# A change to a kernel

A Trainium2 kernel in raw Bass. Each change is traced through the code before it is run; then its result is given, and at the end why.

## The inputs

From the reference program:

~~~python
kernel_name = 'mk_metaformer_d2_conv_nhwc768_r4_6e9143'
~~~

The reference program's inputs, by name, type and shape:

~~~text
x: float32 [8, 16, 16, 192]
L0_conv_w_qkv: float32 [576, 192]
L0_conv_b_qkv: float32 [576]
L0_conv_w_proj: float32 [192, 192]
L0_conv_b_proj: float32 [192]
L0_ffn_Wg: float32 [32, 192]
L0_ffn_e_bias: float32 [32]
L0_ffn_W_gate_up: float32 [32, 192, 928]
L0_ffn_W_down: float32 [32, 464, 192]
L0_ffn_Wsg: float32 [192, 928]
L0_ffn_Wsu: float32 [192, 928]
L0_ffn_Wsd: float32 [928, 192]
L1_conv_Wq: float32 [192, 192]
L1_conv_bq: float32 [192]
L1_conv_Wk: float32 [192, 192]
L1_conv_bk: float32 [192]
L1_conv_Wv: float32 [192, 192]
L1_conv_bv: float32 [192]
L1_conv_Wo: float32 [192, 192]
L1_conv_bo: float32 [192]
L1_ffn_norm1_w: float32 [192]
L1_ffn_w_qkv: float32 [192, 288]
L1_ffn_w_out: float32 [192, 192]
L1_ffn_norm2_w: float32 [192]
L1_ffn_w_router: float32 [192, 16]
L1_ffn_w_gate_up: float32 [16, 192, 768]
L1_ffn_w_down: float32 [16, 384, 192]
~~~

## The kernel

This version passes the check below. Parts that the changes do not touch are left out, as marked.

~~~python
from contextlib import ExitStack
import numpy as np
import concourse.bass as bass
from concourse import mybir
P = 128
B, IMG, C = 8, 16, 192
NT = B * IMG * IMG // P
TOK = NT * P
NH, HD = 12, 16
WIN = 7
KC, KP, KH = 2, C // 2, C - P
E0, I0, IS0, TOP0, CAP = 32, 464, 928, 6, 48
# ... lines 13 to 17 left out
E1, FF, NKV = 16, 384, 3
REP = NH // NKV
DC1 = FF // P
NSORT = 2 * TOK // P + E1
KW0 = 11 * IMG
BIG = 3.0e38
NEG = -1.0e30
RING = 5
REG = TOK // P
NBLOCK = E1 * REG + 1
WRING = 8
TURN = 8
EARLY = 12
TOKC, FIRST, ROW1 = C + KH, C + KH + 1, C + KH + 2
# ... lines 32 to 35 left out
RALL = 33792
F32 = mybir.dt.float32
BF16 = mybir.dt.bfloat16
I32 = mybir.dt.int32
U32 = mybir.dt.uint32
ALU = mybir.AluOpType
ACT = mybir.ActivationFunctionType
AX = mybir.AxisListType.X
CF = {}
CB = {}
def _lay(table, items):
    at = 0
    for name, n in items:
        table[name] = (at, n)
        at += n
    return at
NCF = _lay(CF, [("ident", P), ("iota_slot", CAP), ("iota_tok", P), ("cos", 2 * HD), ("sin", 2 * HD),
                ("tiles", 16), ("sorted", NSORT), ("half", 2), ("neg", 6), ("back", 1), ("place", NT + 2), ("experts", E1), ("spread", P), ("regions", E1), ("limit", 2), ("upto", E1 * E1)])
NCB = _lay(CB, [("identb", P), ("tri", P), ("ones", P), ("mask_n", 4 * KW0), ("mask_w", 512),
                ("mask_c0", 512), ("mask_c1", 512), ("tokinfo", 6)])
def constants():
    f = np.zeros((P, NCF), np.float32)
    b = np.zeros((P, NCB), np.float32)
    p = np.arange(P)
    def put(arr, table, name, val):
        at, n = table[name]
        arr[:, at:at + n] = np.asarray(val, np.float32).reshape(P, n) if np.ndim(val) > 1 else val
    put(f, CF, "ident", np.eye(P))
    put(f, CF, "iota_slot", np.arange(CAP))
    put(f, CF, "iota_tok", np.arange(P))
    s = np.arange(2)[None, :, None] * P + p[:, None, None]
    inv = (1.0 / np.float32(10000.0) ** (np.arange(0, HD, 2, dtype=np.float32) / HD)).astype(np.float32)
    ang = (s.astype(np.float32) * inv[None, None, :]).astype(np.float32)
    put(f, CF, "cos", np.concatenate([np.cos(ang), np.cos(ang)], 2).reshape(P, -1))
    put(f, CF, "sin", np.concatenate([np.sin(ang), np.sin(ang)], 2).reshape(P, -1))
    put(f, CF, "tiles", np.arange(16) * P)
    put(f, CF, "sorted", np.arange(NSORT))
    put(f, CF, "half", np.stack([p < SLOT, p >= SLOT], 1))
    put(f, CF, "neg", np.repeat([-0.5, 1e-6, 1e-5], 2))
    put(f, CF, "back", -P)
    put(f, CF, "place", np.arange(NT + 2)[None, :] * P + p[:, None])
    put(f, CF, "experts", 1 + np.arange(E1))
    put(f, CF, "regions", TOK * np.arange(E1))
    put(f, CF, "limit", 2 * TOK + np.arange(2)[None, :] * P + p[:, None])
    e = np.arange(E1)
    put(f, CF, "upto", np.tile((e[None, :] <= e[:, None]).reshape(1, -1), (P, 1)))
    put(f, CF, "spread", (p[:, None] % 32 == HD) & (p[:, None] // 32 == p[None] // 32))
    put(b, CB, "identb", np.eye(P))
    put(b, CB, "tri", (p[:, None] < p[None, :]))
    put(b, CB, "ones", 1.0)
    start = np.clip(np.arange(IMG) - WIN // 2, 0, IMG - WIN)
    m = np.zeros((P, 2, 2, KW0))
    for t, k0 in ((0, 0), (1, 2 * P - KW0)):
        q, k = t * P + p, k0 + np.arange(KW0)
        qr, qc, kr, kc = q // IMG, q % IMG, k // IMG, k % IMG
        seen = ((kr[None] >= start[qr][:, None]) & (kr[None] < start[qr][:, None] + WIN)
                & (kc[None] >= start[qc][:, None]) & (kc[None] < start[qc][:, None] + WIN))
        m[:, t] = np.where(seen, 0.0, NEG)[:, None, :]
    put(b, CB, "mask_n", m.reshape(P, -1))
    w = np.where(p[:, None] // IMG == p[None] // IMG, 0.0, NEG)
    put(b, CB, "mask_w", np.tile(w, (1, 4)))
    c0 = np.where(p[:, None] >= p[None], 0.0, NEG)
    put(b, CB, "mask_c0", np.tile(c0, (1, 4)))
    k2 = np.arange(2 * P)
    put(b, CB, "mask_c1", np.tile(np.where(P + p[:, None] >= k2[None], 0.0, NEG), (1, 2)))
    put(b, CB, "tokinfo", np.stack([np.zeros(P), p, np.ones(P), np.ones(P), p, np.ones(P)], 1))
# ... lines 102 to 138 left out
def build(nc, d, out):
    ctx = ExitStack()
    with ctx:
        def sb(name, shape, dt=F32):
            return ctx.enter_context(nc.sbuf_tensor(name, shape, dt))
# ... lines 144 to 147 left out
        def cst(name):
            at, n = CF[name]
            return cf[:, at:at + n]
# ... lines 151 to 153 left out
        ident = cst("ident")
        x_all = sb("x_all", [P, NT, C])
        m_row = sb("m_row", [P, 2, ROW1])
        mask12_all = sb("mask12_all", [P, NT, 2, E1], BF16)
        before_all = sb("before_all", [P, NT + 1, E1], BF16)
        w12_all = sb("w12_all", [P, NT, 2])
# ... lines 160 to 168 left out
        R = sb("R", [P, RALL])
        low, high = [0], [RALL]
        def carve(words, at_end):
# ... lines 172 to 178 left out
            return R[:, start:start + words]
        ring = [carve(GUW0 + DNW0, False) for _ in range(2)]
        wsgu = carve(3 * IS0, False).rearrange("p (s f) -> p s f", s=3)
        wsd = carve(SC * C, False).rearrange("p (c f) -> p c f", c=SC)
        ring.append(R[:, low[0] - 3 * IS0 - SC * C:low[0]])
        def half(k):
# ... lines 185 to 198 left out
        ring.insert(2, R[:, high[0]:high[0] + GUW0 + DNW0])
# ... lines 200 to 208 left out
        ring.insert(3, R[:, high[0]:high[0] + GUW0 + DNW0])
# ... lines 210 to 215 left out
        def slot_row(j):
            at = rows_at[j // HP] + j % HP * ROW
            return R[:, at:at + ROW]
        def pair_w(j0, j1):
            at = rows_at[j0 // HP] + C + 2 * HP * (j0 // HP)
            return R[:, at:at + HP * (ROW + 2)].rearrange("p (j c) -> p j c", j=HP)[:, j0 % HP:(j1 - 1) % HP + 1, 0:2]
# ... lines 222 to 244 left out
        ids_i = sb("ids_i", [P, NPAIR], I32)
        ids_rel = sb("ids_rel", [P, NPAIR])
        scratch = sb("scratch", [P, 32])
        h_words = sb("h_words", [P, 2 * I0])
        h_sb = h_words[:, :].rearrange("p (r f) -> p r f", r=2)
        tmp = h_words[:, 0:2 * C].rearrange("p (t c) -> p t c", t=2)
        hTs_words = sb("hTs_words", [P, 2 * 4 * P])
        hTs = hTs_words[:, :].rearrange("p (r t) -> p r t", r=2)
        qk = hTs_words[:, 0:4 * NH * HD].rearrange("p (r e) -> p r e", e=HD)
        xs_words = sb("xs_words", [P, WRING * ROW1])
        xs = xs_words[:, 0:2 * C].rearrange("p (r c) -> p r c", r=2)
        xf = xs_words[:, :].rearrange("p (r c) -> p r c", r=WRING)
        qk_window = R[:, 0:4 * NH * HD].rearrange("p (r e) -> p r e", e=HD)
        at = 4 * NH * HD
# ... lines 259 to 264 stand in the diff
        xcT = R[:, at:at + KC * 2 * P].rearrange("p (k t) -> p k t", k=KC)[0:KP, :, :]
        at += KC * 2 * P
        mT = R[:, at:at + KC * 2 * P].rearrange("p (k t) -> p k t", k=KC)[0:KP, :, :]
        at += KC * 2 * P
        assert at <= low[0]
        comb_s = [w.bitcast(BF16).rearrange("p (t j k) -> p t j k", t=2, j=NPAIR)
                  for w in (hT_words, R[:, at:at + SC * 2 * P])]
        w1_ring = [R[:, at + j * W1:at + (j + 1) * W1] for j in range(WRING)]
        at += WRING * W1
        y_back = R[:, at:at + 2 * NT * C].rearrange("p (k n c) -> p k n c", k=2, n=NT)
        assert at + 2 * NT * C <= RALL - 4 * FF
        rope_c = xs_words[:, 0:15 * HD].rearrange("p (h e) -> p h e", e=HD)
        rope_s = sb("rope_s", [P, 15, HD])[:, :, :]
        v_causal = sb("v_causal", [P, 2, NKV, HV])
        xsT = sb("xsT", [P, 2, KC, P])
        wslot = sb("wslot", [P, NPAIR, 2])
        wsl = sb("wsl", [P, NPAIR])
        y_f = sb("y_f", [P, 2, C])
        counts = sb("counts", [P, 6, E1])
        cmp = sb("cmp", [P, E1, 16])
        cmp2 = sb("cmp2", [P, NSORT - EARLY, E1])
        cmp3 = sb("cmp3", [P, NSORT - EARLY, E1])
        slot_g = sb("slot_g", [P, 2, E1])
        slot_m = sb("slot_m", [P, 3, 2, E1])
        slots = sb("slots", [P, 3, 2])
        slots_i = sb("slots_i", [P, 2, 2], I32)
        tile_e = sb("tile_e", [P, NSORT - EARLY])
        tile_ei = sb("tile_ei", [P, NSORT], I32)
# ... lines 293 to 299 stand in the diff
        early = sb("early", [P, E1 + 2])
        ahead_by = sb("ahead_by", [P, E1])
        h1 = R[:, RALL - 4 * FF:RALL].rearrange("p (r f) -> p r f", r=4)
        BK = [ctx.enter_context(nc.psum_tensor(f"bank{j}", [P, 512], F32)) for j in range(8)]
        S0, S1, T0, T1, O0, O1, M0, M1 = BK
        PT, OB = [T0, T1], [O0, O1]
        LOGITS, RANKS = M1[:, 2 * C:2 * C + 2 * E1], M1[:, 2 * C + 2 * E1:2 * C + 4 * E1]
        TOTAL = M1[:, 2 * C + 4 * E1:2 * C + 5 * E1]
        def score_bank(a, u):
            return ((M0, S0, S1) if a is CAUSAL else (S0, S1, M0))[u % 3]
        POS, IDS = 2 * C, 2 * C + 2 * E0
        GU = [(S0, S1), (O0, O1)]
        GATE = [(T0, T1), (O0, O1), (S0, S1)]
        GP = SC // 2
        rows0 = nc.dram_tensor("rows0", [TOK, C + E0], F32)
        sorted_x = nc.dram_tensor("sorted_x", [(NBLOCK + 4) * P, ROW1], F32)
        token_y = nc.dram_tensor("token_y", [2 * TOK + 2 * P, C], F32)
        rows0_t = rows0[:, :].rearrange("(i t p) c -> i p t c", t=2, p=P)
        S = {}
        def s(name):
            if name not in S:
                S[name] = sem(name)
            return S[name]
        def per_image(a, name):
            return {"scores": a.n, "max": a.n, "exp": a.n, "pt": a.n, "pv": 2 * NB, "pta": a.by_act, "ptd": a.by_dve,
                    "read": 2, "norm": 2, "ot": 2, "den": 2, "qkT": 4 if a is CAUSAL else 6, "qkTa": 3,
                    "qkTd": 1 if a is CAUSAL else 3, "qkv": 2 if a is CAUSAL else 3,
                    "v": 0 if a is CAUSAL else 1}.get(name, 1)
        def psem(name, a=None):
            return s(f"causal_{name}" if a is CAUSAL and name in ("qkv", "read") else f"att_{name}")
        def count(a, name, i, k):
            if a is NEIGH or (a is CAUSAL and name in ("qkv", "read")):
                return i * per_image(a, name) + k
            if name in ("qkv", "read"):
                return i * per_image(a, name) + (B * per_image(NEIGH, name) + k)
            windows, causals = (i, max(0, i - 1)) if a is WINDOW else (min(i + 2, B), i)
            return (B * per_image(NEIGH, name) + windows * per_image(WINDOW, name)
                    + causals * per_image(CAUSAL, name) + k)
        def await_(eng, a, name, i, k):
            eng.wait_ge(psem(name, a), count(a, name, i, k))
        for n in ("cf_loaded", "cb_loaded", "x0_loaded", "x1_loaded", "x_loaded", "wqkv_loaded", "wproj_loaded", "router_loaded",
                  "shared_loaded", "wsd_loaded", "wc_loaded",
                  "wf_loaded", "row_stored", "set",
                  "a_var", "a_rstd", "a_xn", "a_tn", "a_xT", "a_xTc", "a_logits", "a_expl", "a_mask", "a_pos",
# ... lines 344 to 350 stand in the diff
            s(n)
        for j in range(NPAIR // 2):
            s(f"b_rows{j}")
        for j in range(2 * RING):
            s(f"ring{j}")
        for r in range(2):
            for n in ("b_gu", "b_silu", "b_h", "b_hT", "b_hTc"):
                s(f"{n}{r}")
        for j in range(WRING):
            s(f"f_loaded{j}")
        for n in ("qkv", "read", "parts", "v", "qkT", "qkTa", "qkTd", "scores", "max", "exp", "pt", "pta", "ptd", "pv",
                  "norm", "ot", "den", "oT", "oTc", "proj"):
            psem(n)
# ... lines 364 to 387 left out
        def piece_cols(pieces, width):
            order = sorted(range(len(pieces)), key=lambda c: -pieces[c][1])
# ... lines 390 to 403 left out
        def split_qk(a, i, link):
# ... lines 405 to 411 left out
            def first():
# ... lines 413 to 430 left out
            return [first,
# ... lines 432 to 445 left out
        def attention_pe(pe, a, i, extra={}):
# ... lines 447 to 529 left out
            for t in range(2):
                await_(pe, a, "norm", i, t + 1)
                for k in range(KC):
                    ins = nc.tensor.transpose(M0[0:KP, k * 256 + t * P:k * 256 + (t + 1) * P],
# ... lines 534 to 536 left out
        def projected(a, i):
            return M0 if a is CAUSAL or a is WINDOW and i == 0 else T0
# ... lines 539 to 584 left out
        def attention_act(act, a, i, before={}, last=lambda: None, turned=lambda: None):
# ... lines 586 to 613 left out
            nc.scalar.activation(xnT[:, :, :], M0[0:KP, :].rearrange("p (k t) -> p k t", k=KC), ACT.Copy)\
# ... lines 615 to 628 left out
        def transpose_rows(rows, first, second):
            nc.tensor.transpose(M0[:, first:first + P], rows[:, 0:P], ident)
            for k in range(2):
                ins = nc.tensor.matmul(M0[half(k), second:second + P], rows[:, P:C], ident, start=True, stop=True)
            return ins
        def rows_of(k, t):
            return slice(0, P) if k == 0 else half(t)
        def transpose_pair(pe, src, bank=M0):
# ... lines 637 to 641 left out
        def copy_pair(dst, bank=M0):
            return nc.scalar.activation(dst[:, :, :], bank[0:KP, :].rearrange("p (k t) -> p k t", k=KC), ACT.Copy)
        def qk_banks(a, i):
            return enumerate((M0, M1) if a is WINDOW and i == 1 else (S0, S1))
# ... lines 646 to 681 left out
        def turns(eng, n, body, first=0):
            with eng.Fori(first, n - 1) as i:
                body(i, True)
            body(n - 1, False)
        def tile_x(i, t):
            return x_all[:, bass.ds(2 * i + t, 1), :].rearrange("p a c -> p (a c)")
        def image_x(i):
            return x_all[:, bass.ds(2 * i, 2), :]
        def two(psum_cols):
            return psum_cols.rearrange("p (t c) -> p t c", t=2)
# ... lines 692 to 709 left out
        ty = [token_y[k * TOK:(k + 1) * TOK, :].rearrange("(n p) c -> p n c", p=P) for k in range(2)]
# ... lines 711 to 717 left out
        def _(sp):
# ... lines 719 to 730 left out
            sp.dma_start(x_all[:, 4:NT, :], x_d[:, 4:NT, :]).then_inc(s("x_loaded"), 16)
# ... lines 732 to 741 left out
            sp.wait_ge(s("set"), 1)
            sp.dma_start(sx[NBLOCK - 1], empty).then_inc(s("zeroed"), 16)
            with sp.Fori(0, B) as i:
                sp.wait_ge(s("a_row"), i + 1)
                sp.dma_start(rows0_t[bass.ds(i, 1), :, :, :].rearrange("a p t c -> (a p) t c"), row0)\
                    .then_inc(s("row_stored"), 16)
                sp.dma_start(sz[bass.ds(i, 1)].rearrange("a p n c -> (a p) n c"),
                             empty.unsqueeze(1).to_broadcast([P, E1 * REG // B, ROW1])).then_inc(s("zeroed"), 16)
# ... lines 750 to 754 left out
            for j0 in range(RING, NPAIR, 2):
# ... lines 756 to 759 left out
                for j in range(j0, last):
                    sp.wait_ge(s("b_y"), (j - RING) // 2 + 1)
# ... lines 762 to 764 left out
            def load_weights(t, j, ready=lambda: None):
                expert = sp.value_load(tile_ei[0:1, bass.ds(t, 1)], min_val=0, max_val=E1 - 1)
                ready()
                sp.dma_start(w1_ring[j], d["ffn1_w"][bass.ds(expert, 1)].rearrange("a p w -> (a p) w"))\
                    .then_inc(s(f"ring{j}"), 16)
            def load_rows(t, j, ready=lambda: None):
                block = sp.value_load(tile_bi[0:1, bass.ds(t, 1)], min_val=0, max_val=NBLOCK - 1)
                ready()
                sp.dma_start(xf[:, j, :], sx[bass.ds(block, 1)].rearrange("a p c -> (a p) c"))\
# ... lines 774 to 781 left out
            for t in range(2, WRING):
                load_rows(t, t)
            for t in range(4, WRING):
                load_weights(t, t)
            def rows_ahead(t, j):
                load_rows(t + WRING, j, lambda: (sp.wait_ge(s("f_xT"), t + 1), sp.wait_ge(s("f_place"), t + 1)))
            def weights_ahead(t, j):
                load_weights(t + WRING, j, lambda: sp.wait_ge(s("f_y"), t + 1))
            for t in range(EARLY - WRING):
                rows_ahead(t, t)
            for t in range(EARLY - WRING):
                weights_ahead(t, t)
            sp.wait_ge(s("e_tiles"), 2)
            sp.wait_ge(s("scattered"), 64 * B)
            for t in range(EARLY - WRING, WRING):
                rows_ahead(t, t)
            def f_body(n, more, j0=0):
                for j in range(j0, TURN, 2):
                    t = n * TURN + j
                    for r in range(2):
                        if more:
                            weights_ahead(t + r, j + r)
                    for r in (4, 5):
                        if more and (more != "last" or j + r < TURN):
                            rows_ahead(t + r, (j + r) % WRING)
            f_body(0, True, EARLY - WRING)
# ... lines 808 to 815 stand in the diff
                    sp.dma_start(y_back[:, k, n0:n1, :], ty[k][:, n0:n1, :]).then_inc(s(f"back{b}"), 16)
            o = out.rearrange("(n p) c -> p n c", p=P)
            for n in range(NT):
                sp.wait_ge(s("g_out"), n + 1)
                sp.dma_start(o[:, n, :], x_all[:, n, :]).then_inc(s("stored"), 16)
            sp.wait_ge(s("stored"), 16 * NT)
        @block.gpsimd
        def _(pool):
            def root(link, src, eps, dst=rstd):
                link(nc.gpsimd.tensor_tensor(dst[:, :], src, cst("neg")[:, eps:eps + 2], ALU.add))
                return nc.gpsimd.tensor_tensor(dst[:, :], dst[:, :], cst("neg")[:, 0:2], ALU.pow)
            pool.wait_ge(s("cf_loaded"), 16)
            link = Links(pool, s("a_pool"), 0, 0)
            def a_root(link, k, eps):
# ... lines 830 to 832 left out
            def a_body(i, more):
                link = Links(pool, s("a_pool"), i, 2)
                link.base = link.base + 1
                if more:
# ... lines 837 to 843 left out
            for j in range(NPAIR):
                pool.indirect_dma_start(out=slot_row(j), out_offset=None, in_=rows0[:, :],
                                        in_offset=bass.IndirectOffsetOnAxis(ids_i[:, j:j + 1], 0))\
# ... lines 847 to 859 left out
            def c_onehot(i, t):
                for j in range(NPAIR):
                    ins = nc.gpsimd.tensor_scalar(comb_s[i % 2][:, t, j, :], cst("iota_tok"), ids_rel[:, j:j + 1], None,
# ... lines 863 to 865 left out
                link(nc.gpsimd.tensor_tensor(ids_rel[:, :], ids_rel[:, :], cst("back").to_broadcast([P, NPAIR]),
                                             ALU.add))
            def c_scatter(m):
                pool.wait_ge(s("c_slots"), m + 1)
                for k in range(2):
                    for t in range(2):
                        pool.indirect_dma_start(out=sorted_x[:, :],
                                                out_offset=bass.IndirectOffsetOnAxis(slots_i[:, k, t:t + 1], 0),
                                                in_=m_row[:, t, :], in_offset=None).then_inc(s("scattered"), 16)
            for t in range(2):
                c_onehot(0, t)
            pool.wait_ge(s("b_y"), 6)
# ... lines 878 to 882 left out
            for i in range(-1, B):
                if i >= 1:
                    c_root("h", i - 1)
                if 0 <= i < B - 2:
                    w_root(i + 2)
                if i + 3 < B:
                    c_onehot(i + 3, 0)
                if i < 0:
                    c_onehot(i + 3, 1)
                if i + 1 < B:
                    c_root("ln", i + 1)
                    c_root("u", i + 1)
                if 0 <= i < B - 3:
                    c_onehot(i + 3, 1)
# ... lines 897 to 915 stand in the diff
                act.wait_ge(s("a_xT"), k)
                copy_pair(headT, S0).then_inc(s("a_xTc"), 1)
            a_head(0, 1)
            run(qk_copies_act(act, NEIGH, 0))
            def a_body(i, more):
                attention_act(act, NEIGH, i, last=lambda: a_head(i + 1, i + 2))
                act.wait_ge(s("a_tT"), i + 1)
                nc.scalar.activation(xnT_all[:, :, :], M0[:, :].rearrange("p (k t) -> p k t", k=KC), ACT.Copy)\
                    .then_inc(s("a_tTc"), 1)
                act.wait_ge(s("a_logits"), i + 1)
                nc.scalar.activation(expl[:, :, :], two(M1[:, 0:2 * E0]), ACT.Exp, scale=-1.0).then_inc(s("a_expl"), 1)
                for g in range(GP):
                    act.wait_ge(s("a_gu"), GP * i + g + 1)
# ... lines 929 to 932 left out
                nc.scalar.activation(scratch[:, 12:13], cst("neg")[:, 0:1], ACT.Exp)
                if more:
                    run(qk_copies_act(act, NEIGH, i + 1))
            turns(act, B, a_body)
            def b_rows(jj):
                act.wait_ge(s("b_xT"), jj + 1)
                nc.scalar.activation(xsT[:, :, :, :], M0[:, :].rearrange("p (r k t) -> p r k t", r=2, k=KC),
                                     ACT.Copy).then_inc(s("b_xTc"), 1)
            b_rows(0)
            def b_body(jj, more):
# ... lines 943 to 945 left out
                if more:
# ... lines 947 to 954 left out
            def c_head(m):
                act.wait_ge(s("c_xT"), m + 1)
                copy_pair(xcT, M0 if m else O0).then_inc(s("c_xTc"), 1)
# ... lines 958 to 1021 left out
            def f_rows(t, j):
                act.wait_ge(s("f_xT"), t + 1)
                nc.scalar.activation(xsT[:, j % 2, :, :], PT[j % 2][:, 0:2 * P].rearrange("p (k t) -> p k t", k=KC),
                                     ACT.Copy).then_inc(s("f_xTc"), 1)
            def f_silu(t, j):
                act.wait_ge(s("f_gu"), t + 1)
                nc.scalar.activation(h1[:, j % 4, :], GU[j % 2][0][:, 0:FF], ACT.Silu).then_inc(s("f_silu"), 1)
# ... lines 1029 to 1031 left out
            for t in range(2):
                f_silu(t, t)
# ... lines 1034 to 1037 left out
            def f_body(n, more):
                for j in range(0, TURN, 2):
                    t = n * TURN + j
                    for r in (2, 3):
                        if more or j + r < TURN:
                            f_silu(t + r, j + r)
                    for r in (4, 5):
                        if more or j + r < TURN:
                            f_rows(t + r, j + r)
            turns(act, NSORT // TURN, f_body)
        @block.vector
        def _(dve):
# ... lines 1050 to 1061 left out
            nc.vector.memset(m_row[:, :, :], 0.0)
            ahead = [("a_done", 1), ("row_stored", 16), ("b_yc", 1), ("f_yc", 2)]
            for n, (name, by) in enumerate(ahead):
                nc.vector.memset(scratch[:, 16 + n:17 + n], 0.0).then_inc(s(name), by)
            def a_norm(link, i, k):
                return (lambda: ln_stats(link, i, s("a_var")),
                        lambda: (dve.wait_ge(s("a_rstd"), k), ln_apply(xn, i).then_inc(s("a_xn"), 1)))
            link = Links(dve, s("a_link"), 0, A_FIRST)
            dve.wait_ge(s("cf_loaded"), 16)
            dve.wait_ge(s("x0_loaded"), 16)
            run(a_norm(link, 0, 1))
            dve.wait_ge(s("cb_loaded"), 16)
            nc.vector.tensor_copy(cb[:, :], y0_words[:, 0:NCB])
            nc.vector.tensor_copy(tokinfo[:, :, :], y0_words[:, CB["tokinfo"][0]:NCB].rearrange("p (t n) -> p t n", t=2))
            nc.vector.tensor_scalar(m_row[:, :, TOKC], cst("place")[:, 0:2], -2.0 * P, None, ALU.add)
            nc.vector.memset(empty, 0.0).then_inc(s("e_empty"), 1)
            dve.wait_ge(s("e_empty"), 1)
            nc.vector.tensor_copy(empty[:, TOKC:TOKC + 1], cst("place")[:, NT + 1:NT + 2]).then_inc(s("set"), 1)
            dve.wait_ge(s("wqkv_loaded"), 32)
            conv_qk_dve(dve, NEIGH, brow, 0)
            conv_v_dve(dve, NEIGH, brow, 0)
            run(split_qk(NEIGH, 0, link))
            link.end()
            dve.wait_ge(s("set"), 1)
            nc.vector.memset(onehot[0][:, :, :], 0.0)
            nc.vector.memset(onehot[1][:, :, :], 0.0)
            run(qk_copies_dve(dve, NEIGH, 0))
            dve.wait_ge(s("x1_loaded"), 16)
            def a_tail(link, i):
                dve.wait_ge(s("a_shared"), i + 1)
                link(nc.vector.tensor_tensor(image_x(i), image_x(i), two(M1[:, 0:2 * C]), ALU.add))
                dve.wait_ge(s("a_ids"), i + 1)
                link(nc.vector.tensor_tensor(ids_acc[:, :, :], ids_acc[:, :, :],
                                             M1[:, IDS:IDS + 3 * NPAIR].rearrange("p (j n) -> p j n", n=3), ALU.add))
                link(nc.vector.tensor_scalar(tokinfo[:, :, 0], tokinfo[:, :, 0], 2.0, None, ALU.add))
                nc.vector.memset(scratch[:, 15:16], 0.0).then_inc(s("a_done"), 1)
            def a_body(i, more, first=False):
                link = Links(dve, s("a_link"), i, LINKS["A"])
                link.base = link.base + (A_FIRST if first else A_FIRST - A_TAIL)
                between = {}
                if more:
# ... lines 1103 to 1107 left out
                if not first:
                    a_tail(link, i - 1)
                await_(dve, NEIGH, "proj", i, 1)
                link(nc.vector.tensor_tensor(image_x(i), image_x(i), two(T0[:, 0:2 * C]), ALU.add))
                ln_stats(link, i, s("a_var"))
                dve.wait_ge(s("a_rstd"), 2 * i + (3 if more else 2))
                dve.wait_ge(s("row_stored"), 16 * i + 16)
                ln_apply(row0, i).then_inc(s("a_tn"), 1)
                if more:
# ... lines 1117 to 1120 left out
                if first:
# ... lines 1122 to 1146 left out
                for g in range(GP):
# ... lines 1148 to 1150 left out
                    if g == 1:
                        dve.wait_ge(s("a_pos"), i + 1)
                        link(nc.vector.tensor_tensor(pos[:, :, :], two(M1[:, POS:POS + 2 * E0]), sig[:, :, :], ALU.add))
                    if g in (1, 2):
                        t = g - 1
                        nc.vector.tensor_tensor(onehot[t][:, :, 0:CAP],
                                                cst("iota_slot").unsqueeze(1).to_broadcast([P, E0, CAP]),
                                                pos[:, t, :].unsqueeze(2).to_broadcast([P, E0, CAP]), ALU.is_equal)\
                            .then_inc(s("a_onehot"), 1)
                if more:
# ... lines 1161 to 1163 left out
                if more and not first:
                    link.end()
            a_body(0, True, True)
            turns(dve, B, a_body, first=1)
# ... lines 1168 to 1178 left out
            nc.vector.tensor_tensor(x_all[:, 2 * B - 2:2 * B, :], x_all[:, 2 * B - 2:2 * B, :], two(M0[:, 0:2 * C]), ALU.add)\
                .then_inc(s("a_done"), 1)
            def slot_weights(j0, j1, n):
                for step, ins in enumerate((
                        lambda: nc.vector.tensor_tensor(wslot[:, j0:j1, :], pair_w(j0, j1),
                                                        cst("half").unsqueeze(1).to_broadcast([P, j1 - j0, 2]), ALU.mult),
# ... lines 1185 to 1188 left out
            def b_body(jj, more):
# ... lines 1190 to 1197 left out
                dve.wait_ge(s("b_y"), jj + 1)
                link(nc.vector.tensor_tensor(y_f[:, :, :], two(M1[:, 0:2 * C]),
                                             wsl[:, bass.ds(2 * jj, 2)].unsqueeze(2).to_broadcast([P, 2, C]), ALU.mult))
                def part(k):
                    return y0_all[:, bass.ds(2 * jj, 2), k, :]
                nc.vector.memset(scratch[:, 14:15], 0.0).then_inc(s("b_yc"), 1)
                link(nc.vector.tensor_copy(part(0), y_f[:, :, :]))
                link(nc.vector.tensor_tensor(y_f[:, :, :], y_f[:, :, :], part(0), ALU.subtract))
                link(nc.vector.tensor_copy(part(1), y_f[:, :, :]))
                link(nc.vector.tensor_tensor(part(2), y_f[:, :, :], part(1), ALU.subtract))
# ... lines 1208 to 1219 left out
            def combine(m):
                dve.wait_ge(s("c_comb"), 2 * m + 2)
                link(nc.vector.tensor_tensor(image_x(m), image_x(m), two((T1 if m == 1 else M1)[:, 0:2 * C]), ALU.add))
# ... lines 1223 to 1240 left out
            def causal_sums(m):
                await_(dve, CAUSAL, "proj", m, 1)
                link(nc.vector.tensor_tensor(image_u(m), image_u(m), two(M0[:, 0:2 * C]), ALU.add))
                u_ready()
                link(nc.vector.tensor_tensor(image_x(m), image_x(m), image_u(m), ALU.add))
            def m_rows(m):
                if m:
                    dve.wait_ge(s("scattered"), 64 * m)
                nc.vector.tensor_scalar(m_row[:, :, TOKC], m_row[:, :, TOKC], 2.0 * P, None, ALU.add)
                rms(1, "h", m, m_row, "c_mr")
            def rotate(m, t):
# ... lines 1252 to 1255 left out
                for wait, dst, tab in ((link.inc, rope_c, "cos"), (link, rope_s, "sin")):
                    wait(nc.vector.tensor_tensor(dst, raw, cst(tab)[:, t * HD:(t + 1) * HD].unsqueeze(1)
# ... lines 1258 to 1267 left out
            def highest_logit(i):
                dve.wait_ge(s("c_logits"), i + 1)
                nc.vector.tensor_reduce(wsum[:, :, 0], two(LOGITS), AX, ALU.max, negate=True)\
# ... lines 1271 to 1307 left out
            def sorted_rows(i):
# ... lines 1309 to 1311 left out
                link(nc.vector.tensor_tensor(slot_g[:, :, :], two(RANKS),
                                             cst("regions").unsqueeze(1).to_broadcast([P, 2, E1]), ALU.add))
                link.inc(nc.vector.tensor_tensor(slot_m[:, 0, :, :], slot_g[:, :, :], chosen(1), ALU.mult))
                link.inc(nc.vector.tensor_tensor(slot_m[:, 1, :, :], slot_g[:, :, :], chosen(0), ALU.mult))
                link(nc.vector.tensor_tensor(slot_m[:, 2, :, :], chosen(1),
                                             cst("experts").unsqueeze(1).to_broadcast([P, 2, E1]), ALU.mult))
                link(nc.vector.tensor_reduce(slots[:, :, :], slot_m[:, :, :, :], AX, ALU.add))
                link.inc(nc.vector.tensor_copy(m_row[:, :, C:TOKC], m_row[:, :, P:C]))
# ... lines 1320 to 1366 left out
            def c_causal(i):
                if i + 1 < B:
                    await_(dve, WINDOW, "proj", i + 1, 1)
                    link(nc.vector.tensor_tensor(image_x(i + 1), image_x(i + 1),
                                                 two(projected(WINDOW, i + 1)[:, 0:2 * C]), ALU.add))
# ... lines 1372 to 1411 left out
            def upto(dst, row):
                elink(nc.vector.tensor_tensor(cmp[:, :, :], row.unsqueeze(1).to_broadcast([P, E1, E1]),
                                              cst("upto").rearrange("p (a b) -> p a b", a=E1), ALU.mult))
                elink(nc.vector.tensor_reduce(dst, cmp[:, :, :], AX, ALU.add))
            def tiles_of(kind):
                elink(nc.vector.tensor_tensor(cmp[:, :, :], counts[:, 0, :].unsqueeze(2).to_broadcast([P, E1, 16]),
                                              cst("tiles").unsqueeze(1).to_broadcast([P, E1, 16]), kind))
                elink(nc.vector.tensor_reduce(counts[:, 1, :], cmp[:, :, :], AX, ALU.add))
            def compared(n):
                elink(nc.vector.tensor_tensor(cmp2[:, 0:n, :], counts[:, 2, :].unsqueeze(1).to_broadcast([P, n, E1]),
                                              cst("sorted")[:, 0:n].unsqueeze(2).to_broadcast([P, n, E1]), ALU.is_le))
# ... lines 1423 to 1434 left out
            def first_sums():
                elink(nc.vector.tensor_scalar(counts[:, 3, :], counts[:, 1, :], -1.0, float(REG), ALU.mult, ALU.add), False)
                upto(counts[:, 2, :], counts[:, 1, :])
            def first_blocks():
                compared(EARLY)
                elink(nc.vector.tensor_tensor(tile_b[:, 0:EARLY], tile_b[:, 0:EARLY], cst("sorted")[:, 0:EARLY], ALU.add))
# ... lines 1441 to 1446 left out
            def rest_sums():
                elink(nc.vector.tensor_copy(counts[:, 0, :], TOTAL))
                tiles_of(ALU.is_gt)
                upto(counts[:, 2, :], counts[:, 1, :])
            def rest_blocks():
                elink(nc.vector.tensor_tensor(counts[:, 2, :], counts[:, 2, :], early[:, 1:E1 + 1], ALU.subtract), False)
                elink(nc.vector.tensor_tensor(counts[:, 3, :], ahead_by[:, :], counts[:, 1, :], ALU.subtract))
                compared(NSORT - EARLY)
            def rest_done():
                n = NSORT - EARLY
                elink(nc.vector.tensor_tensor(tile_b[:, 0:n], tile_b[:, 0:n], cst("sorted")[:, 0:n], ALU.add))
                elink(nc.vector.tensor_scalar(tile_bi[:, EARLY:NSORT], tile_b[:, 0:n], early[:, 1:2], float(NBLOCK - 1),
# ... lines 1459 to 1472 left out
            def f_place(t, j, k):
                x, at = xf[:, j % WRING, :], slice(j % WRING, j % WRING + 1)
                dve.wait_ge(s(f"f_loaded{j % WRING}"), 16 * k + 16)
                nc.vector.tensor_tensor(second[:, at], x[:, FIRST:FIRST + 1], tile_n[:, bass.ds(t, 1)], ALU.not_equal)\
                    .then_inc(s("f_link"), 1)
                dve.wait_ge(s("f_link"), t + 1)
                nc.vector.scalar_tensor_tensor(places[:, at], second[:, at], float(TOK), x[:, TOKC:TOKC + 1],
                                               ALU.mult, ALU.add).then_inc(s("f_place"), 1)
            def f_mult(t, j):
                dve.wait_ge(s("f_silu"), t + 1)
                nc.vector.tensor_tensor(h1[:, j % 4, :], h1[:, j % 4, :], GU[j % 2][1][:, 0:FF], ALU.mult)\
                    .then_inc(s("f_h"), 1)
# ... lines 1485 to 1492 left out
            highest_logit(B - 1)
            probabilities(B - 1)
            highest()
            strike()
            masks(B - 1)
            earlier(B - 1)
            def f_body(n, more, first=False, mixed={}, after={}):
                for j in range(0, TURN, 2):
                    t = n * TURN + j
                    for r in (2, 3):
                        if more or j + r < TURN:
                            f_mult(t + r, j + r)
                    run(mixed.get(j, []))
# ... lines 1506 to 1519 stand in the diff
            turns(dve, NSORT // TURN, f_body, first=1)
            for b in range(BACK):
                dve.wait_ge(s(f"back{b}"), 32)
                n0, n1 = b * NT // BACK, (b + 1) * NT // BACK
                for k in range(2):
                    for n in range(n0, n1):
                        ins = nc.vector.scalar_tensor_tensor(x_all[:, n, :], y_back[:, k, n, :], w12_all[:, n, k:k + 1],
                                                             x_all[:, n, :], ALU.mult, ALU.add)
                        ins.then_inc(s("g_out" if k else "g_link"), 1)
                    if k == 0:
                        dve.wait_ge(s("g_link"), n1)
        @block.tensor
        def _(pe):
# ... lines 1533 to 1541 left out
            pe.wait_ge(s("set"), 1)
# ... lines 1543 to 1549 left out
            def a_body(i, more):
                if more:
# ... lines 1552 to 1556 left out
                ins.then_inc(s("a_tT"), 1)
                if more:
                    conv_v_pe(pe, NEIGH, headT, wqkv, i + 1)
                pe.wait_ge(s("a_done"), i + 1)
                pe.wait_ge(s("a_tTc"), i + 1)
# ... lines 1562 to 1602 left out
                if more:
# ... lines 1604 to 1606 left out
                if more:
# ... lines 1608 to 1611 left out
                if more:
# ... lines 1613 to 1615 left out
                if not more:
                    slot_ids(NPAIR // 2, NPAIR)
                    pe.wait_ge(s("a_h"), GP * i + GP)
                    shared_down(0, 2 * SC, M0)
# ... lines 1620 to 1636 left out
            def b_rows(jj):
                pe.wait_ge(s(f"b_rows{jj}"), 32)
                if jj:
                    pe.wait_ge(s("b_xTc"), jj)
                for r in range(2):
                    ins = transpose_rows(slot_row(2 * jj + r)[:, 0:C], r * 256, r * 256 + P)
                ins.then_inc(s("b_xT"), 1)
            def b_gate_up(jj):
                for r in range(2):
# ... lines 1646 to 1648 left out
                    if r == 0:
                        pe.wait_ge(s("b_xTc"), jj + 1)
                    banks = ((S0, S1), (O0, O1))[r]
                    for part, bank in enumerate(banks):
                        for h in range(2):
                            nc.tensor.matmul(bank[half(h), 0:I0], xsT[:, r, 0, half(h)],
                                             w[:, (2 * h + part) * I0:(2 * h + part + 1) * I0],
                                             start=True, stop=False)
                    for h in range(2):
                        for part, bank in enumerate(banks):
                            ins = nc.tensor.matmul(bank[half(h), 0:I0], xsT[half(part), r, 1, half(h)],
                                                   w[half(part), (4 + h) * I0:(5 + h) * I0],
# ... lines 1661 to 1665 left out
            def b_body(jj, more):
                if more:
# ... lines 1668 to 1674 left out
                pe.wait_ge(s("b_yc"), jj + 1)
# ... lines 1676 to 1686 left out
                ins.then_inc(s("b_y"), 1)
                if more:
# ... lines 1689 to 1707 left out
            def c_head(m, bank=M0):
                pe.wait_ge(s("c_xn"), m + 1)
                transpose_pair(pe, xn, bank).then_inc(s("c_xT"), 1)
            def m_head(m):
                pe.wait_ge(s("c_mr"), m + 1)
# ... lines 1713 to 1827 left out
            def f_xT(t, j, k):
                pe.wait_ge(s(f"f_loaded{j % WRING}"), 16 * k + 16)
                for part in range(2):
                    ins = nc.tensor.transpose(PT[j % 2][:, part * P:(part + 1) * P],
                                              xf[:, j % WRING, part * P:(part + 1) * P], ident)
                ins.then_inc(s("f_xT"), 1)
            def f_gate_up(t, j, n):
                for r in range(2):
                    pe.wait_ge(s(f"ring{(j + r) % WRING}"), weights_landed((j + r) % WRING, n * (TURN // WRING) + (j + r) // WRING))
                    w = w1_ring[(j + r) % WRING]
# ... lines 1838 to 1842 left out
                for r in range(2):
                    w = w1_ring[(j + r) % WRING]
                    for c in range(DC1):
                        for part in range(2):
                            ins = nc.tensor.matmul(GU[r][part][:, c * P:(c + 1) * P],
                                                   w[half(part), 2 * FF + c * P:2 * FF + (c + 1) * P],
                                                   xsT[half(part), r, 1, :], start=False, stop=(c == DC1 - 1))
                    ins.then_inc(s("f_gu"), 1)
            def f_down(t, j):
                for r in range(2):
                    w = w1_ring[(j + r) % WRING]
                    for c in range(DC1):
                        ins = nc.tensor.matmul(M0[:, r * C:(r + 1) * C], h1[:, (j + r) % 4, c * P:(c + 1) * P],
                                               w[:, GUW1 + c * C:GUW1 + (c + 1) * C], start=(c == 0), stop=(c == DC1 - 1))
                    ins.then_inc(s("f_y"), 1)
            for t in range(2):
                f_xT(t, t, 0)
            pe.wait_ge(s("f_xTc"), 2)
            f_gate_up(0, 0, 0)
            for t in range(2, 4):
                f_xT(t, t, 0)
            m_head(B - 1)
            pe.wait_ge(s("c_u"), nth_square("h", B - 1))
            def f_body(n, more, mixed={}, behind={}):
                for j in range(0, TURN, 2):
                    t = n * TURN + j
                    pe.wait_ge(s("f_h"), t + 2)
                    run(mixed.get(j, []))
                    if more or j + 2 < TURN:
                        pe.wait_ge(s("f_xTc"), t + 4)
                        f_gate_up(t + 2, j + 2, n)
                    for r in (4, 5):
                        if more or j + r < TURN:
                            f_xT(t + r, j + r, n * (TURN // WRING) + (j + r) // WRING)
                    run(behind.get(j, []))
                    pe.wait_ge(s("f_yc"), t + 2)
                    f_down(t, j)
            f_body(0, True, {0: [lambda: logits(B - 1)]}, {0: [lambda: ranks(B - 1)]})
            turns(pe, NSORT // TURN, f_body, first=1)
SHAPES = {"x": (TOK, C), "cf": (P, NCF), "cb": (P, NCB), "L0_conv_w_qkv": (C, 3 * C), "L0_conv_w_proj": (C, C),
# ... lines 1883 to 1896 left out
def kernel(**inputs):
# ... lines 1898 to 1903 left out
        return np.ascontiguousarray(np.broadcast_to(np.concatenate(vs)[None], (P, sum(len(v) for v in vs))))
    even_odd = np.concatenate([np.arange(0, HD, 2), np.arange(1, HD, 2)])
    order = [h * HD + even_odd for h in range(NH + NKV)] + [np.arange((NH + NKV) * HD, (NH + 2 * NKV) * HD)]
# ... lines 1907 to 1914 left out
    data = {
        "x": a["x"].reshape(TOK, C), "cf": cf, "cb": cb,
# ... lines 1917 to 1929 left out
    for name, shape in SHAPES.items():
# ... lines 1931 to 1933 left out
        d[name] = nc.dram_tensor(f"in_{name}", v.shape, _mybir.dt.from_np(v.dtype), kind="ExternalInput").ap()
    out = nc.dram_tensor("out_x", (TOK, C), F32, kind="ExternalOutput").ap()
# ... lines 1936 to 1938 left out
~~~

## The check

Each version is built for the chip and then run in the instruction-level simulator with its race detector on. The run must end, and the outputs must be finite and agree with the reference within bounds. A version can fail by a data race, a semaphore race, a deadlock, NaN or inf, wrong values, a read of memory that it has not written, or a refusal by the build. The simulator fills memory that was never written with NaN and refuses most reads of bytes that still belong to an earlier tile. The race detector takes semaphore waits and drains, with what follows from them, as order. Queue order serves between TensorE's matmuls and transposes, except in the row-tile case below; on another engine it does not order a compute instruction's write after an earlier compute instruction's read, whatever the distance. It also counts as data races, when nothing orders them, two engines on one PSUM bank and 32-partition quadrant, reads included; two matmuls from different row tiles of one tiling mode into one bank and quadrant; and two Pool instructions in which different Q7 cores both read or both write the same 16 partitions, the cores being counted from each operand's start partition. A wait on an engine's compute instruction covers its earlier compute instructions. Most reads of SBUF or PSUM bytes last written under another tensor's name are refused, padding included.

## Change 1, to the kernel above

~~~diff
--- before.py
+++ after.py
@@ -259,6 +259,7 @@
         u_all = R[:, at:at + NT * C].rearrange("p (n c) -> p n c", n=NT)
         at += NT * C
         qkv_c = R[:, at:at + 2 * 18 * HD].rearrange("p (t c) -> p t c", t=2)
+        y_rows = R[:, at:at + 4 * C].rearrange("p (k c) -> p k c", k=4)
         at += 2 * 18 * HD
         xw = R[:, at:at + 2 * C].rearrange("p (t c) -> p t c", t=2)
         at += 2 * C
@@ -293,7 +294,7 @@
         tile_b = sb("tile_b", [P, NSORT - EARLY])
         tile_bi = sb("tile_bi", [P, NSORT], I32)
         empty = cmp2[:, :, :].rearrange("p a b -> p (a b)")[:, 0:ROW1]
-        place_i = sb("place_i", [P, 2], I32)
+        place_i = sb("place_i", [P, 4], I32)
         second = sb("second", [P, WRING])
         places = sb("places", [P, WRING])
         tile_n = sb("tile_n", [P, NSORT])
@@ -344,7 +345,7 @@
                   "a_onehot", "a_ids", "a_gu", "a_silu", "a_h", "a_shared", "a_row", "a_link", "a_pool", "a_done",
                   "b_idf", "b_weights", "b_link", "b_done",
                   "c_onehot", "c_comb", "c_link", "c_var", "c_u", "c_ss", "c_rstd", "c_xn", "c_xT", "c_xTc",
-                  "c_mr", "a_tT", "a_tTc", "b_xT", "b_xTc", "b_y", "b_yc", "f_xT", "f_xTc", "f_y", "f_yc", "f_gu", "f_silu", "f_h", "f_link", "f_stored0", "f_stored1",
+                  "c_mr", "a_tT", "a_tTc", "b_xT", "b_xTc", "b_y", "b_yc", "f_xT", "f_xTc", "f_y", "f_yc", "f_gu", "f_silu", "f_h", "f_link", "f_stored0", "f_stored1", "f_stored2", "f_stored3",
                   "c_logits", "c_negmax", "c_expl", "c_pool", "c_masks", "c_rank", "c_slots", "c_done", "w_var", "w_rstd", "w_xn", "w_xT", "w_xTc", "c_raw", "m_xT", "m_xTc",
                   "e_link", "e_tiles", "scattered", "zeroed", "f_place", "f_go", "e_empty", "g_link", "g_out", "stored",
                   "back0", "back1", "back2", "back3"):
@@ -808,8 +809,8 @@
             with sp.Fori(1, NSORT // TURN - 2) as n:
                 f_body(n, True)
             f_body(NSORT // TURN - 2, "last")
-            for r in range(2):
-                sp.wait_ge(s(f"f_stored{r}"), 16 * (NSORT // 2))
+            for k in range(4):
+                sp.wait_ge(s(f"f_stored{k}"), 16 * (NSORT // 4))
             for b in range(BACK):
                 n0, n1 = b * NT // BACK, (b + 1) * NT // BACK
                 for k in range(2):
@@ -897,19 +898,20 @@
                 if i >= 1:
                     c_scatter(i - 1)
             c_root("h", B - 1)
-            def f_body(n, more):
-                for r in range(2):
-                    t = 2 * n + r
+            def f_body(n, ks):
+                for k in ks:
+                    t = 4 * n + k
                     pool.wait_ge(s("f_yc"), t + 3)
                     nc.gpsimd.tensor_tensor(scratch[:, 25:26], cst("back"), cst("back"), ALU.add).then_inc(s("f_go"), 1)
                     pool.indirect_dma_start(out=token_y[:, :],
-                                            out_offset=bass.IndirectOffsetOnAxis(place_i[:, r:r + 1], 0),
-                                            in_=y_f[:, r, :], in_offset=None).then_inc(s(f"f_stored{r}"), 16)
+                                            out_offset=bass.IndirectOffsetOnAxis(place_i[:, k:k + 1], 0),
+                                            in_=y_rows[:, k, :], in_offset=None).then_inc(s(f"f_stored{k}"), 16)
                     pool.wait_ge(s("f_go"), t + 1)
-            f_body(0, True)
+            f_body(0, (0, 1))
             c_scatter(B - 1)
-            with pool.Fori(1, NSORT // 2) as n:
-                f_body(n, True)
+            f_body(0, (2, 3))
+            with pool.Fori(1, NSORT // 4) as n:
+                f_body(n, (0, 1, 2, 3))
         @block.scalar
         def _(act):
             def a_head(i, k):
@@ -1506,14 +1508,15 @@
                     for r in (4, 5):
                         if more or j + r < TURN:
                             f_place(t + r, j + r, n * (TURN // WRING) + (j + r) // WRING)
+                    at = j % 4
                     for r in range(2):
-                        if not first or j:
-                            dve.wait_ge(s(f"f_stored{r}"), 16 * (n * (TURN // 2) + j // 2))
+                        if not first or j >= 4:
+                            dve.wait_ge(s(f"f_stored{at + r}"), 16 * (n * (TURN // 4) + j // 4))
                         dve.wait_ge(s("f_place"), t + r + 1)
-                        nc.vector.tensor_tensor(place_i[:, r:r + 1], places[:, (j + r) % WRING:(j + r) % WRING + 1],
+                        nc.vector.tensor_tensor(place_i[:, at + r:at + r + 1], places[:, (j + r) % WRING:(j + r) % WRING + 1],
                                                 cst("limit")[:, r:r + 1], ALU.min)
                     dve.wait_ge(s("f_y"), t + 2)
-                    nc.vector.tensor_copy(y_f[:, :, :], two(M0[:, 0:2 * C])).then_inc(s("f_yc"), 2)
+                    nc.vector.tensor_copy(y_rows[:, at:at + 2, :], two(M0[:, 0:2 * C])).then_inc(s("f_yc"), 2)
                     run(after.get(j, []))
             f_body(0, True, True, {0: [lambda: weights(B - 1), lambda: sorted_rows(B - 1)]},
                    {0: [rest_sums], 2: [rest_blocks], 4: [rest_done]})
~~~

### Trace

1. The diff, hunk by hunk.
   - Views: `y_rows`, 4*C = 768 words of R per partition, starts where `qkv_c` starts.
   - `place_i` grows from 2 to 4 int32 columns.
   - Semaphores `f_stored2` and `f_stored3` are added.
   - SP: the final waits become four, each 16 * (NSORT // 4).
   - Pool: `f_body` takes a tuple of slots, t = 4*n + k, and scatters `y_rows[:, k, :]` through `place_i[:, k:k + 1]` into `token_y`. `c_scatter(B - 1)` stays after t = 1, and the loop becomes 1 to NSORT // 4.
   - DVE: waits, place column and output copy use at = j % 4. The operand `cst("limit")[:, r:r + 1]` keeps r in 0..1.

2. Constants. IMG = 16 and B = 8 give NT = 16 and TOK = 2048. NSORT = 2*2048/128 + 16 = 48, TURN = 8, six turns. NSORT // 4 = 12. `token_y` has 2*TOK + 2*P = 4352 rows, of which 4096..4351 are spare.

3. Do the slot counts agree? DVE at t = 8n + j waits for slot k = j%4 + r at 16*(2n + j//4).
   - First turn: j = 0 and 2 do not wait, since slots 0..3 are unused. j = 4 and 6 wait for 16, the scatters of t = 0..3.
   - n = 1, j = 2: slots 2 and 3 wait for 32. They were used at t = 2, 6 and t = 3, 7, two scatters of 16 each.
   - Last, n = 5, j = 6: 16*(10 + 1) = 176. Slot 2 was used at t = 2, 6, ..., 42, eleven times.
   - Pool issues k = 0..3 for n = 0..11, twelve per slot, so the final 192 is met exactly.
   
   Each reuse therefore waits for a full completion of the same buffer, with one DMA in flight per semaphore. This closes the count question and any intermediate-count hazard.

4. Can Pool read early? `pool.wait_ge(s("f_yc"), t + 3)` starts from the preset 2. Pair 0 raises it to 4, which admits t = 0 and 1. Pair 1 raises it to 6, which admits t = 2 (5) and t = 3 (6). At t = 47 it needs 50 = 2 + 48. The `f_yc` increment sits on the copy into `y_rows`, after both `place_i` writes on DVE, and a wait on an engine's compute instruction covers its earlier compute instructions. Offsets and data are both covered.

5. Could Pool's split first body deadlock? Pool runs t = 0, 1, then `c_scatter(B - 1)`, then t = 2, 3. The scatter waits for `c_slots`. DVE runs `sorted_rows(B - 1)` in `mixed` at j = 0, before the pair 0 copy. DVE at j = 2 needs no `f_stored`, and at j = 4 it needs t = 0, 1, already issued. PE's `f_down` waits for `f_yc`. No cycle shows.

6. Does `y_rows` overwrite something live? It covers `qkv_c` (2*18*16 = 576 words) and the first 192 words of `xw`. These hold the causal qkv and window rows. The first write follows `dve.wait_ge(s("f_y"), t + 2)`, a PE increment issued after PE's attention work, so PE readers are covered. The code that uses `qkv_c` and `xw` is mostly left out, so other readers cannot be checked line by line. The name of the tensor is R in both cases, so the other-name rule does not apply. `w1_ring` and `y_back` are carved at later offsets, after the `at +=` lines, and do not overlap. Nothing printed shows a fault here.

7. Operand legality: the copy takes `M0[:, 0:2 * C]`, fp32 PSUM, into an fp32 SBUF view [P, 2, C] with the same shape on both sides. at + 2 is at most 4. The indirect source is [P, C], contiguous in each partition. SBUF growth is 8 bytes per partition.

8. Which rows of `token_y` does each scatter write? DVE computes `places` = `second` * TOK + x[TOKC] and takes the minimum with `limit`. From `constants`, `limit` column r is 2*TOK + r*P + p. A padding row holds `empty`, whose TOKC is `cst("place")[:, NT + 1:NT + 2]` = 17*128 + p = 2176 + p, and whose FIRST is 0. Experts are numbered from 1, so for such a tile `second` = 1 and the place is 4224 + p. The minimum gives 4096 + p for r = 0 and 4224 + p for r = 1.
   
   So padding lands in one of only two spare blocks, chosen by the parity of t.

9. Can two scatters with one parity be in flight? Before the change, DVE at t + 2 waited for `f_stored{r}` of t before writing the place, so scatter t + 2 was issued after scatter t had completed. The two blocks of `limit` matched two scatters in flight.
   
   Now take t = 44 (k = 0) and t = 46 (k = 2). For t = 46, n = 5 and j = 6, DVE waits for `f_stored2` >= 176, the scatter of t = 42. Its `f_stored0` waits reach only 176 (t = 40), met at t = 44. Pool waits for `f_yc` and then `f_go`. `f_go` counts the small `tensor_tensor`, not the DMA. Nothing waits for scatter 44 before scatter 46 is issued.
   
   Does the shared Pool queue order them? The Trainium skill's DMA page, under "Two DMAs through the same engine are not ordered", says a later descriptor's completion does not mean an earlier write is done, and that the completion semaphore is the ordering available. So it does not.

10. Do both tiles hold padding at the same partition? There are 4096 routed rows in 16 expert groups, each rounded up to 128. The tiles needed are 32 + padding/128, and padding is at most 16*127 = 2032, so at most 47. Ordinary remainders average about half a tile per expert, giving about 40. The rest point at the block NBLOCK - 1 (`rest_done` clamps with `float(NBLOCK - 1)`), which is all `empty`.
    
    Tiles 44 and 46 are then both full padding, and both write rows 4096..4223 of `token_y`. Tiles 45 and 47 both write 4224..4351. Two partial tiles at distance 2 collide as well, at the high partitions. The exact routing is not visible, but a run of trailing empty tiles is nearly certain.

11. Would the detector see it by rows? If an indirect scatter counted as the whole destination, t = 0 and t = 1 would already collide in the passing version, and so would the four scatters of `c_scatter`. That leaves treatment by actual rows, or none for indirect destinations. The two-column `limit`, which otherwise has no purpose, fits the first. Whether indirect writes are left out cannot be settled from the lines.

12. Values: spare rows are never read back, because `ty` stops at 2*TOK = 4096. SP waits for all four semaphores before `y_back`. Real rows have distinct places. So no wrong output follows, only the unordered writes.

13. Weighing. The slot protocol, counts, final waits and bounds hold. The overlay on `qkv_c`/`xw` is an unverified but lesser risk. The leading fault is that four scatters in flight share two spare blocks of `token_y`: scatter t and scatter t + 2 write the same DRAM rows with no wait between them. The forecast is a data race.

Verdict before the run: it fails with a data race (chance of passing: 21 in 100).

### Result

The version failed with a data race.

~~~text
RaceCondition: Single-core race (core 0)
WRITE(token_y) without proper synchronization with prior op WRITE(token_y) that updates f_stored0 to 64, but this WRITE only waited on f_stored0 >= 48. Both are SDMA packets (numbered per (queue, engine) ring, over the whole run, in the order their producers registered them): prior is packet #60 on SWDGE queue 0 (qPoolDynamic) engine 8; current is packet #62 on SWDGE queue 0 (qPoolDynamic) engine 8: same ring (engine 8), but no packet from #60 up to (not including) #62 carries DMB or WB, and a bit on the later packet itself orders nothing before it. Remedy: DMB or WB on the earlier packet (or  [cut]
Prior Instruction I-1928 :  PL DMACopy out=[dt.float32@token_y_set:[[192, 4352], [1, 192]]] in=[dt.float32@R_set+3840:[[33792, 128], [1, 192]], dt.int32@place_i_set:[[4, 128], [1, 1]], R[Pool_last_index_1926]] queue=qPoolDynamic mode=Copy oob_is_err=True cce_op=AluOpType.bypass single_packet=False ant_dge_precooked=False  update:S[f_stored0]+=16
Current Instruction I-1948 :  PL DMACopy out=[dt.float32@token_y_set:[[192, 4352], [1, 192]]] in=[dt.float32@R_set+4224:[[33792, 128], [1, 192]], dt.int32@place_i_set+2:[[4, 128], [1, 1]], R[Pool_last_index_1946]] queue=qPoolDynamic mode=Copy oob_is_err=True cce_op=AluOpType.bypass single_packet=False ant_dge_precooked=False  update:S[f_stored2]+=16
~~~

## Trying a fix

Step 9 found it. `f_stored0` reaching 64 is the scatter of t = 12; the current one, updating `f_stored2`, is t = 14, which waited only for 48, t = 8. Step 8's two spare blocks must become four, with padding places above every limit. The message's remedy is cut.

~~~diff
--- before.py
+++ after.py
@@ -51,5 +51,5 @@
     return at
 NCF = _lay(CF, [("ident", P), ("iota_slot", CAP), ("iota_tok", P), ("cos", 2 * HD), ("sin", 2 * HD),
-                ("tiles", 16), ("sorted", NSORT), ("half", 2), ("neg", 6), ("back", 1), ("place", NT + 2), ("experts", E1), ("spread", P), ("regions", E1), ("limit", 2), ("upto", E1 * E1)])
+                ("tiles", 16), ("sorted", NSORT), ("half", 2), ("neg", 6), ("back", 1), ("place", NT + 2), ("experts", E1), ("spread", P), ("regions", E1), ("limit", 4), ("upto", E1 * E1)])
 NCB = _lay(CB, [("identb", P), ("tri", P), ("ones", P), ("mask_n", 4 * KW0), ("mask_w", 512),
                 ("mask_c0", 512), ("mask_c1", 512), ("tokinfo", 6)])
@@ -77,5 +77,5 @@
     put(f, CF, "experts", 1 + np.arange(E1))
     put(f, CF, "regions", TOK * np.arange(E1))
-    put(f, CF, "limit", 2 * TOK + np.arange(2)[None, :] * P + p[:, None])
+    put(f, CF, "limit", 2 * TOK + np.arange(4)[None, :] * P + p[:, None])
     e = np.arange(E1)
     put(f, CF, "upto", np.tile((e[None, :] <= e[:, None]).reshape(1, -1), (P, 1)))
@@ -315,5 +315,5 @@
         rows0 = nc.dram_tensor("rows0", [TOK, C + E0], F32)
         sorted_x = nc.dram_tensor("sorted_x", [(NBLOCK + 4) * P, ROW1], F32)
-        token_y = nc.dram_tensor("token_y", [2 * TOK + 2 * P, C], F32)
+        token_y = nc.dram_tensor("token_y", [2 * TOK + 4 * P, C], F32)
         rows0_t = rows0[:, :].rearrange("(i t p) c -> i p t c", t=2, p=P)
         S = {}
@@ -1079,5 +1079,5 @@
             nc.vector.memset(empty, 0.0).then_inc(s("e_empty"), 1)
             dve.wait_ge(s("e_empty"), 1)
-            nc.vector.tensor_copy(empty[:, TOKC:TOKC + 1], cst("place")[:, NT + 1:NT + 2]).then_inc(s("set"), 1)
+            nc.vector.tensor_copy(empty[:, TOKC:TOKC + 1], cst("limit")[:, 3:4]).then_inc(s("set"), 1)
             dve.wait_ge(s("wqkv_loaded"), 32)
             conv_qk_dve(dve, NEIGH, brow, 0)
@@ -1515,5 +1515,5 @@
                         dve.wait_ge(s("f_place"), t + r + 1)
                         nc.vector.tensor_tensor(place_i[:, at + r:at + r + 1], places[:, (j + r) % WRING:(j + r) % WRING + 1],
-                                                cst("limit")[:, r:r + 1], ALU.min)
+                                                cst("limit")[:, at + r:at + r + 1], ALU.min)
                     dve.wait_ge(s("f_y"), t + 2)
                     nc.vector.tensor_copy(y_rows[:, at:at + 2, :], two(M0[:, 0:2 * C])).then_inc(s("f_yc"), 2)
~~~

Each slot k now owns spare rows 4096 + 128k + p. Padding carries 4480 + p, so the minimum picks the slot's limit whatever `second` is, and the largest row, 4607, fits 4608. Reuse of a block follows the existing `f_stored` wait. The simulated run reached t = 14, so all four first writes over `qkv_c` and `xw` likely passed. Risks are two more constant words and left-out users of these constants. Chance of passing: 88 in 100.

The patched version passed the check.

The run confirms four spare blocks with slot-indexed limits. The patched version passed and was not run on a chip. It cures the fault, gives up no overlap and keeps four slots, for 256 more rows of `token_y`. The cause's "padding places above every limit" asks too much: not below suffices, since `empty` now carries the last limit itself. Nor must the blocks become four: two would do if scatter t + 2 waited for the completion of scatter t, which would give up the added overlap. No hunk was tested alone. That left-out lines tolerate the constants' new layout was a guess; the build and run raised no objection.

## Why change 1 failed

Two DMA writes to the same bytes need the first one's full completion before the second is issued. The printed part of the message's remedy names a barrier bit on the earlier packet, and the Trainium skill's DMA page says that sharing a queue or an engine orders no write after an earlier write; a kernel author has the completion semaphore. Before the change, each slot had its own spare block, so the wait for `f_stored{r}` protected both. With four slots, scatters t and t + 2 have different semaphores, while `limit` still clamped their padding to the same block. On a chip only spare rows are at stake, and `ty` stops at 4096, so only the checker objects (not run).

The trace in hindsight. Steps 8 and 9 decided it: two `limit` columns, and no wait between scatter t and scatter t + 2. Step 9 worked tiles 44 and 46. The reported pair comes far earlier, at 12 and 14, likely the case of partial tiles that step 10 mentioned. Recounted: 12 scatters per slot, 176 and 192, at most 47 tiles, 768 - 576 = 192 words. The result settles step 11's doubt: these indirect writes are not exempt, and they pass when the spare rows are distinct. Step 8 rested on `tile_n`, whose filling is left out, and step 10 on guessed routing; the patched version's padding value reaches every limit whatever `second` is. Step 6's other readers of `qkv_c` and `xw` stayed unseen; the patched version keeps that overlay and passed.

To carry over. When more scatters are allowed in flight, count the dump rows that padding is clamped to as well as the source and index buffers. Scatters that may be in flight together need separate dump rows; where they share some, the later one must wait for the earlier one's full completion. Where a minimum picks the dump block, the padding place must not lie below any slot's limit.
